# A change to a kernel

A Trainium2 kernel in Tile. Each change is traced through the code before it is run; then its result is given, and at the end why.

## The inputs

The reference program's inputs, by name, type and shape:

~~~text
x: float32 [32, 128, 128]
ctx_1024: float32 [32, 128, 128]
L0_attn_ddlerp_w: float32 [128, 128]
L0_attn_mix_r: float32 [128]
L0_attn_mix_k: float32 [128]
L0_attn_mix_v: float32 [128]
L0_attn_mix_g: float32 [128]
L0_attn_mix_w: float32 [128]
L0_attn_r_w: float32 [128, 128]
L0_attn_k_w: float32 [128, 128]
L0_attn_v_w: float32 [128, 128]
L0_attn_g_w: float32 [128, 128]
L0_attn_w_w: float32 [128, 128]
L0_attn_out_w: float32 [128, 128]
L0_attn_gn_weight: float32 [128]
L0_attn_gn_bias: float32 [128]
L0_xattn_wq_w: float32 [128, 1024]
L0_xattn_wq_b: float32 [1024]
L0_xattn_wk_w: float32 [128, 1024]
L0_xattn_wk_b: float32 [1024]
L0_xattn_wv_w: float32 [128, 1024]
L0_xattn_wv_b: float32 [1024]
L0_xattn_mk: float32 [1, 128, 1024]
L0_xattn_mv: float32 [1, 128, 1024]
L0_xattn_wo_w: float32 [1024, 128]
L0_xattn_wo_b: float32 [128]
L0_ffn_router_w: float32 [8, 128]
L0_ffn_w1: float32 [8, 512, 128]
L0_ffn_b1: float32 [8, 512]
L0_ffn_w2: float32 [8, 128, 512]
L0_ffn_b2: float32 [8, 128]
L1_attn_mask: int32 [2, 256]
L1_attn_Wq: float32 [128, 128]
L1_attn_Wk: float32 [128, 128]
L1_attn_Wv: float32 [128, 128]
L1_attn_gq: float32 [8]
L1_attn_bq: float32 [8]
L1_attn_gk: float32 [8]
L1_attn_bk: float32 [8]
L1_attn_Wo: float32 [128, 128]
L1_attn_bo: float32 [128]
L1_xattn_W_proj: float32 [128, 128]
L1_xattn_b_proj: float32 [128]
L1_ffn_weight: float32 [128, 128]
L1_ffn_bias: float32 [128]
L1_ffn_delta_w: float32 [128, 4]
L1_ffn_delta_act: float32 [1]
~~~

## The kernel

This version passes the check below. Parts that the changes do not touch are left out, as marked.

~~~python
import bisect
import heapq
import math
from contextlib import ExitStack
import numpy as np
import concourse.bass as bass
import concourse.tile as tile
from concourse import mybir
from concourse._compat import with_exitstack
from concourse.masks import make_identity
F32 = mybir.dt.float32
BF16 = mybir.dt.bfloat16
I32 = mybir.dt.int32
AF = mybir.ActivationFunctionType
ALU = mybir.AluOpType
AX = mybir.AxisListType
PSUM = bass.MemoryType.PSUM
P = 128
NB, T, D = 32, 128, 128
SIZES = (2, 2, 2, 4, 4, 4, 4, 4, 4, 2)
FIRST = tuple(sum(SIZES[:g]) for g in range(len(SIZES)))
NG = len(SIZES)
GB = max(SIZES)
assert sum(SIZES) == NB
H, DH = 16, 8
XH, XD = 16, 64
E, FF = 8, 512
NF = FF // P
# ... lines 29 to 31 left out
WINDOW = 64
COLS = {}
for _name, _n in (("mix_r", 1), ("mix_k", 1), ("mix_v", 1), ("mix_g", 1), ("mix_w", 1),
                  ("gn_w", 1), ("gn_b", 1), ("bq", 8), ("bk", 8),
                  ("bv", 8), ("gq", 1), ("lbq", 1), ("gk", 1), ("lbk", 1)):
    _at = sum(n for _, n in COLS.values())
# ... lines 38 to 50 stand in the diff
    def __init__(self, pool, tag, bufs, shape, name, dt=F32):
        self.pool, self.tag, self.bufs, self.shape, self.name, self.dt = pool, tag, bufs, shape, name, dt
        self.ap, self.left, self.held, self.follow = None, 0, False, []
    def __call__(self):
# ... lines 55 to 60 stand in the diff
    SWITCH, KEEP = 0.13, 0.0
    def __init__(self):
        self.ops, self.seen, self.at, self.size = [], {}, 0.0, 1.0
    def op(self, eng, weight, fn, r=(), w=(), land=0.0, at=None, mode=None):
        i = len(self.ops)
        deps, tiles = set(), []
        for keys, write in ((r, False), (w, True)):
            for key in keys:
                key, part = key if isinstance(key, tuple) and isinstance(key[0], (Ring, str)) else (key, None)
# ... lines 70 to 86 left out
        after = [[] for _ in range(n)]
# ... lines 88 to 97 left out
        turns, modes = {}, dict.fromkeys(engines)
# ... lines 99 to 108 left out
        given = dict.fromkeys(turns, 0)
# ... lines 110 to 177 left out
def decoder_kernel(ctx: ExitStack, tc: tile.TileContext, a: dict, out: bass.AP):
    nc = tc.nc
    vec, act, pool, pe, sync = nc.vector, nc.scalar, nc.gpsimd, nc.tensor, nc.sync
    const = ctx.enter_context(tc.tile_pool(name="const", bufs=1))
    ps_big = ctx.enter_context(tc.tile_pool(name="ps_big", bufs=2, space=PSUM))
    ps_one = ctx.enter_context(tc.tile_pool(name="ps_one", bufs=4, space=PSUM))
    loads = []
    layer0 = ExitStack()
    const0 = layer0.enter_context(tc.tile_pool(name="const0", bufs=1))
    def load(name, shape, src, at=0.0, pool=const):
        t = pool.tile(shape, F32, tag=name, name=name)
        loads.append((at, name, t, src))
        return t
    x = []
    xv = a["x"].rearrange("b t d -> t b d")
    ov = out.rearrange("b t d -> t b d")
    for g in range(NG):
        xg = const.tile([P, SIZES[g], D], F32, tag=f"x{g}", name=f"x{g}")
# ... lines 196 to 210 stand in the diff
    wproj = load("wproj", [P, 2, D], a["woT"].rearrange("(c p) n -> p c n", p=P), at=3)
    fw = load("fw", [P, D], a["fw"], at=3)
    fdw = load("fdw", [P, 4], a["fdw"], at=3)
    def col(name, i=0):
        at, n = COLS[name]
        assert i < n
        return cols[:, at + i : at + i + 1]
    def row(name):
        at, n = ROWS[name]
        return rows[:, at : at + n]
    ident = const.tile([P, P], F32, tag="ident", name="ident")
# ... lines 222 to 239 left out
    vec.scalar_tensor_tensor(out=cenp, in0=hmp.unsqueeze(1).to_broadcast([P, DH, H]),
                             scalar=-1.0 / DH, in1=ident.rearrange("p (d h) -> p d h", h=H),
                             op0=ALU.mult, op1=ALU.add)
    center = const.tile([P, H, DH], F32, tag="center", name="center")
    vec.scalar_tensor_tensor(out=center, in0=hm.unsqueeze(2).to_broadcast([P, H, DH]),
                             scalar=-1.0 / DH, in1=ident.rearrange("p (h d) -> p h d", d=DH),
                             op0=ALU.mult, op1=ALU.add)
# ... lines 247 to 259 left out
    pool.iota(rank, pattern=[[-1, E]], base=E, channel_multiplier=0,
              allow_small_or_imprecise_dtypes=True)
    ut = const.tile([P, P], BF16, tag="ut", name="ut")
    pool.memset(ut, 1.0)
    pool.affine_select(out=ut, in_=ut, pattern=[[1, P]], compare_op=ALU.is_ge, fill=0.0,
                       base=-1, channel_multiplier=-1)
    ones16 = const.tile([P, P], BF16, tag="ones16", name="ones16")
    pool.memset(ones16, 1.0)
# ... lines 268 to 281 stand in the diff
    vec.memset(half[:, 1:2], 0.5 * math.exp(-0.5))
    gn2 = const.tile([P, 2], F32, tag="gn2", name="gn2")
    vec.tensor_scalar_mul(gn2[:, 0:1], col("gn_w"), 0.5)
    vec.tensor_scalar_mul(gn2[:, 1:2], col("gn_b"), 0.5)
    bq8 = const.tile([P, 8], F32, tag="bq8", name="bq8")
# ... lines 287 to 291 left out
    plan = None
    def V(weight, fn, r=(), w=()):
        plan.op("DVE", weight, fn, r, w)
    def A(weight, fn, r=(), w=()):
        plan.op("ACT", weight, fn, r, w)
    def G(weight, fn, r=(), w=(), land=0.0):
        plan.op("POOL", weight, fn, r, w, land)
    def M(weight, fn, r=(), w=(), mode=None):
        plan.op("PE", weight, fn, r, w, mode=mode)
    def S(weight, fn, r=(), w=(), land=3.0):
        plan.op("SP", weight, fn, r, w, land)
    def big(name):
        return Ring(ps_big, "big", 2, [P, 2, 512], name)
    def one(shape, name):
        return Ring(ps_one, "one", 4, shape, name)
    def xk(g):
        return f"x{g}"
    small, work = None, None
    def sm(shape, tag, name, bufs=3, dt=F32):
        return Ring(small, tag, bufs, shape, name, dt)
    def wt(shape, tag, name, bufs=2, dt=F32):
        return Ring(work, tag, bufs, shape, name, dt)
    def statistics(g, tag):
        mv = sm([P, SIZES[g], 2], f"{tag}_mv", f"{tag}_mv{g}", 2)
        ve, rstd, off = (sm([P, SIZES[g]], f"{tag}_{n}", f"{tag}_{n}{g}", 2) for n in ("ve", "rstd", "off"))
# ... lines 317 to 322 left out
        size, plan.size = plan.size, 1.0
        for i in range(SIZES[g]):
            V(0.45, moments(i), [(xk(g), i)], [(mv, i)])
        plan.size = size
        V(0.3, lambda: vec.tensor_scalar_add(ve(), mv()[:, :, 1], LN_EPS), [mv], [ve])
        G(1.0, lambda: pool.tensor_tensor(rstd(), ve(), mhalf[:, 0:SIZES[g]], ALU.pow), [ve], [rstd])
        V(0.3, lambda: vec.scalar_tensor_tensor(out=off(), in0=mv()[:, :, 0], scalar=-1.0, in1=rstd(),
                                                op0=ALU.mult, op1=ALU.mult), [mv, rstd], [off])
# ... lines 331 to 341 stand in the diff
        def fn():
            for i in range(SIZES[g]):
                act.activation(xn()[:, i], x[g][:, i], AF.Identity, scale=rstd()[:, i : i + 1],
                               bias=off()[:, i : i + 1])
        A(1.95, fn, [xk(g), rstd, off], [xn])
# ... lines 347 to 361 left out
        for _ in range(3):
            E(4 * weight, step, [var], [y, t])
    def turn4(g, src, view, name):
        ps = one([P, SIZES[g], T], name)
# ... lines 366 to 370 left out
    def turned(g, src, view, name, tag, bufs=2):
        ps = turn4(g, src, view, f"{name}p")
        t = wt([P, SIZES[g], T], tag, name, bufs)
        A(0.6, lambda: act.copy(t(), ps()), [ps], [t])
        return t
# ... lines 376 to 379 left out
    def add_bias(g, name):
        G(1.27, lambda: pool.tensor_add(x[g], x[g], row(name).unsqueeze(1).to_broadcast([P, SIZES[g], D])),
          ["rows"], [xk(g)])
    def project(g, src, w, name, keys=()):
        y_ps = one([P, SIZES[g], D], name)
        def fn():
            for b in range(SIZES[g]):
# ... lines 387 to 393 stand in the diff
    def rwkv(g):
        start, n = plan.at, SIZES[g]
        early = g < 3
        def w(i):
            return rw[:, i, :]
        def ring(tag, name=None, bufs=1, shape=(P, SIZES[g], T)):
            return wt(list(shape), tag, f"{name or tag}{g}", bufs)
        xn = normal(g, "rw")
        xp = ring("xp", shape=(P, SIZES[g], T + 1))
        ps = turn4(g, xn, same, f"rw_xnp{g}")
# ... lines 404 to 415 left out
        dd = ring("dd")
# ... lines 417 to 421 left out
        dx, la, lb = ring("dx"), ring("la"), ring("lb")
# ... lines 423 to 483 left out
        plan.at = start + 0.2 + SIZES[g] / 5
# ... lines 485 to 497 left out
        rstd = sm([P, SIZES[g], H], "gn_rstd", f"gn_rstd{g}", 1)
# ... lines 499 to 509 left out
    def load_ctxT(g, tag):
        t = wt([P, SIZES[g], T], "ctxT", f"{tag}_ctxT{g}")
        S(0.5, lambda: sync.dma_start(out=t(), in_=a["ctxT"][:, FIRST[g] * T : (FIRST[g] + SIZES[g]) * T]
                                      .rearrange("p (b t) -> p b t", t=T)), [], [t])
        return t
    def value_bias():
# ... lines 516 to 524 stand in the diff
            for c in range(8):
                pe.matmul(ps(), rep()[:, c], wo[:, c], start=(c == 0), stop=(c == 7))
        M(2.05, fn, [rep, "wo"], [ps])
        V(0.3, lambda: vec.tensor_add(row("wo_b"), row("wo_b"), ps()), [ps], ["rows"])
    def xattn0(g):
        start, n = plan.at, SIZES[g]
        plan.at = start - 0.95
        cT = load_ctxT(g, "xa")
        plan.at = start - 1.5
        xn = normal(g, "xa")
        xnT = turned(g, xn, same, f"xa_xnT{g}", "xa_xnT", 1)
# ... lines 536 to 588 left out
        plan.at = start + n / 4
        y_ps = one([P, n, D], f"xy{g}")
# ... lines 591 to 593 left out
        size, plan.size = plan.size, 1.0
        for b in range(n):
            M(1.85, lambda b=b: out_proj(b), [*outs, "wo"], [(y_ps, b)])
        plan.size = size
        residual(g, y_ps)
    def slot(g, c, b0, q, k, sums):
        m = f"{g}_{c}_{b0}"
        sc = big(f"sc{m}")
# ... lines 602 to 610 left out
        nm = sm([P, 2, 2], "nm", f"nm{m}")
        V(1.22, lambda: vec.tensor_reduce(nm(), sc().rearrange("p j (b k) -> p j b k", k=2 * T), AX.X,
                                          ALU.max, negate=True), [sc], [nm])
        e = wt([P, 2, 2, 2, T], "e", f"e{m}", 3)
        eT = wt([P, 2, 2, 2, T], "eT", f"eT{m}", 3)
        for par in range(2):
            def exps(par=par):
                for b in range(2):
# ... lines 619 to 625 stand in the diff
                    for b in range(2):
                        pe.transpose(tr()[:, half, b], e()[:, par, b, half], ident)
            M(0.44, turn, [(e, par)], [tr])
            if par:
                A(0.6, lambda tr=tr: act.copy(eT()[:, 1], tr()), [tr], [(eT, 1)])
# ... lines 631 to 653 stand in the diff
                pe.matmul(lg_ps()[:, b], xnT()[:, b], rwt, start=True, stop=True)
        M(0.95, logits, [xnT, "rwt"], [lg_ps])
        def st(shape, tag, dt=F32):
            return sm(shape, tag, f"{tag}{g}", 2, dt)
# ... lines 658 to 671 stand in the diff
                                                op0=ALU.mult, op1=ALU.add), [hot1, lg], [rest])
        m2, hot2 = first_max(rest, 2)
# ... lines 674 to 703 stand in the diff
                plan.at = base + 0.1 * (2 * b + i)
                def scatter(b=b, i=i):
                    at = slots[:, i, b0 + b : b0 + b + 1]
                    pool.tensor_copy(at, place[:, i, b0 + b : b0 + b + 1])
# ... lines 708 to 829 stand in the diff
    NVX = 3
# ... lines 831 to 837 stand in the diff
                                                  start=True, stop=True), [t], [ps2])
            V(0.2, lambda w=w, ps2=ps2: vec.tensor_copy(w, ps2()), [ps2], ["wqkv"])
    vxs = []
    def pad_values():
# ... lines 842 to 849 left out
        xnT = turned(g, normal(g, "sa"), same, f"sa_xnT{g}", "xnT")
# ... lines 851 to 853 left out
        size, plan.size = plan.size, 1.0
# ... lines 855 to 860 left out
        plan.size = size
# ... lines 862 to 865 left out
        E, eng, size = (V, vec, 0.6) if g < LEAD else (G, pool, 1.0)
# ... lines 867 to 892 left out
        xnT = turned(g, normal(g, "wa"), same, f"wa_xnT{g}", "xnT")
        add_bias(g, "b_proj")
        return xnT, cT, hqs, vx, vkey, band
    def attention(m, b, qT, kT, headmask, vx, vkey, mask, o):
        n = plan.at
        plan.at = n - 1.2
        km = wt([P, 4, T], "km", f"km{m}")
# ... lines 900 to 916 left out
        for half in range(2):
            def sc(half=half):
                return scs[half]().rearrange("p j (h k) -> p (j h) k", k=T)
            plan.at = n - 1.2
            nm = sm([P, 8], "nm16", f"nm16_{m}_{half}")
            e = wt([P, 8, T], "e16", f"e16_{m}_{half}", 4)
            V(1.22, lambda nm=nm, sc=sc: vec.tensor_reduce(nm(), sc(), AX.X, ALU.max, negate=True),
# ... lines 924 to 930 stand in the diff
                tr = one([P, 4, T], f"tr16_{m}_{half}_{j}")
                def turn(j=j, tr=tr, e=e):
                    for i in range(4):
                        pe.transpose(tr()[:, i], e()[:, 4 * j + i], ident)
                M(0.44, turn, [e], [tr])
# ... lines 936 to 942 left out
        plan.at = n
# ... lines 944 to 949 left out
        M(0.44, turn_back, [avs], [ot])
        rs = sm([P, H], "rs16", f"rs16_{m}")
        def normalise():
            oh = ot().rearrange("p i (j c) -> p (i j) c", c=VP)
            vec.reciprocal(rs(), oh[:, :, DH])
# ... lines 955 to 963 stand in the diff
            vec.tensor_scalar_max(amax(), amax(), 1e-30)
            vec.tensor_single_scalar(amax().bitcast(I32), amax().bitcast(I32), 0x7F800000, ALU.bitwise_and)
            factor(scale(), amax())
            vec.reciprocal(inv(), scale())
        V(1.3 + 1.0 * w, scales, [src], [amax, scale, inv])
        def inverse():
            pool.tensor_mul(t(), view(src()), bc(inv(), 32))
            pool.tensor_scalar(t(), t(), 6.0, -6.0, ALU.min, ALU.max)
        G(3.6 * w, inverse, [src, inv], [t])
        def steps():
            vec.tensor_single_scalar(c().bitcast(I32), t().bitcast(I32), 0x7F800000, ALU.bitwise_and)
            vec.tensor_scalar(c(), c(), 1.0, 4.0, ALU.max, ALU.min)
        V(0.2 + 1.3 * w, steps, [t], [c])
        def rounds():
            vec.scalar_tensor_tensor(out=t(), in0=c(), scalar=RND, in1=t(), op0=ALU.mult, op1=ALU.add)
            vec.scalar_tensor_tensor(out=t(), in0=c(), scalar=-RND, in1=t(), op0=ALU.mult, op1=ALU.add)
        V(0.3 + 2.0 * w, rounds, [c], [t])
        G(2.5 * w, lambda: pool.tensor_mul(t(), t(), bc(scale(), 32)), [scale], [t])
        return t
    fwt = {}
    def ffn_weights():
        for name, src, n in (("fw_f", fdw, 4), ("fa_f", row("d_act"), 1)):
            f = fwt[name] = const.tile([P, n], F32, tag=name, name=name)
# ... lines 987 to 997 stand in the diff
        V(0.2, lambda: vec.tensor_copy(fwt["T"], ps()), [ps], ["fwqT"])
    def ffn(g):
        xn = normal(g, "ff")
        add_bias(g, "f_b")
# ... lines 1002 to 1008 left out
    plan = Plan()
    with tc.tile_pool(name="small0", bufs=1) as small, tc.tile_pool(name="work0", bufs=1) as work:
        for at, name, t, src in loads:
# ... lines 1012 to 1016 left out
        plan.at = -0.5
        value_bias()
        for g in range(NG):
            plan.at, plan.size = FIRST[g] / 4 - 1.7, SIZES[g] / 4
            rwkv(g)
            if g == 0:
                plan.at, plan.size = 0.3, 1.0
                clear()
            plan.at, plan.size = FIRST[g] / 4, SIZES[g] / 4
# ... lines 1026 to 1043 stand in the diff
            jobs += [("sa", g + 1)] * (g + 1 < NG) + [("wa", g)]
# ... lines 1045 to 1051 stand in the diff
            o = wt([P, SIZES[g], H, DH], "o16", f"{tag}_o{g}")
            plan.size = 1.0
            for b in range(SIZES[g]):
                plan.at = n
# ... lines 1056 to 1065 left out
def _layout(i):
# ... lines 1067 to 1069 left out
    rw = [f["L0_attn_ddlerp_w"].T] + [across(f[f"L0_attn_{n}_w"]).T for n in "kgw"]
    rw += [across(f["L0_attn_out_w"].T), f["L0_attn_r_w"].T, f["L0_attn_v_w"].T]
    c = {f"mix_{m}": f[f"L0_attn_mix_{m}"] for m in "rkvgw"}
    c |= {"gn_w": across(f["L0_attn_gn_weight"]), "gn_b": across(f["L0_attn_gn_bias"]),
# ... lines 1074 to 1080 stand in the diff
        "ctx": f["ctx_1024"],
        "ctxT": f["ctx_1024"].reshape(NB * T, D).T,
# ... lines 1083 to 1088 stand in the diff
        "mkT": f["L0_xattn_mk"][0].T,
        "mv": f["L0_xattn_mv"][0],
        "wo": f["L0_xattn_wo_w"],
        "routerT": f["L0_ffn_router_w"].T,
# ... lines 1093 to 1116 left out
~~~

## The check

Each version is built for the chip and then run in the instruction-level simulator with its race detector on. The run must end, and the outputs must be finite and agree with the reference within bounds. A version can fail by a data race, a semaphore race, a deadlock, NaN or inf, wrong values, a read of memory that it has not written, or a refusal by the build. The simulator fills memory that was never written with NaN and refuses most reads of bytes that still belong to an earlier tile. Tile gives a tile its slot at its first write; tiles of one tag take their slots in the order in which the code first writes them, while other ready work may be reordered; a deadlock over slots is found when the kernel is built.

## Change 1, to the kernel above

~~~diff
--- before.py
+++ after.py
@@ -38,13 +38,16 @@
     COLS[_name] = (_at, _n)
 NCOL = sum(n for _, n in COLS.values())
 ROWS = {}
-for _name, _n in (("bv", XH * XD), ("wo_b", D), ("bo", D), ("b_proj", D), ("f_b", D), ("d_act", 1)):
+for _name, _n in (("wo_b", D), ("bo", D), ("b_proj", D), ("f_b", D), ("d_act", 1)):
     _at = sum(n for _, n in ROWS.values())
     ROWS[_name] = (_at, _n)
 NROW = sum(n for _, n in ROWS.values())
 CAP = NB * T
 BLK = 2 * P
 NBLK = (2 * CAP + E * (BLK - 1)) // BLK
+BLK1 = (2 * FIRST[-1] * T - E * (BLK - 1)) // BLK
+LEVELS = CAP // BLK
+ROW = D + 4
 RW_DD, RW_K, RW_G, RW_W, RW_OUT, RW_R, RW_V = range(7)
 NRW = 7
 class Ring:
@@ -55,6 +58,8 @@
         if self.ap is None:
             self.ap = self.pool.tile(self.shape, self.dt, tag=self.tag, bufs=self.bufs, name=self.name)
         return self.ap
+class Given:
+    space = None
 class Plan:
     HANDOVER = {("PE", "ACT"): 0.2, ("PE", "DVE"): 0.2, ("DVE", "PE"): 0.13, ("DVE", "ACT"): 0.17,
                 ("DVE", "POOL"): 0.2, ("ACT", "DVE"): 0.07, ("ACT", "POOL"): 0.15, ("POOL", "DVE"): 0.05}
@@ -196,15 +201,15 @@
         x.append(xg)
     for g in range(NG):
         loads.append((FIRST[g] / 4 - 1.9, f"x{g}", x[g], xv[:, FIRST[g] : FIRST[g] + SIZES[g], :]))
-    rw = load("rw", [P, NRW, D], a["rw"], at=-1.89, pool=const0)
+    rw = load("rw", [P, NRW, D], a["rw"], at=-1.89)
     cols = const.tile([P, NCOL], F32, tag="cols", name="cols")
     sync.dma_start(out=cols, in_=a["cols"])
-    wk = load("wk", [P, XH * XD], a["wk"], at=-1.0, pool=const0)
-    wv = load("wv", [P, XH * XD], a["wv"], at=-0.97, pool=const0)
-    wq = load("wq", [P, XH * XD], a["wq"], at=-0.98, pool=const0)
+    wk = load("wk", [P, XH * XD], a["wk"], at=-1.0)
+    wv = load("wv", [P, XH * XD], a["wv"], at=-0.97)
+    wq = load("wq", [P, XH * XD], a["wq"], at=-0.98)
     rows = load("rows", [P, NROW], a["rows"].partition_broadcast(P), at=-0.96)
-    mkT = load("mkT", [P, 8, T], a["mkT"].rearrange("(c p) m -> p c m", p=P), at=-0.95, pool=const0)
-    mvx = load("mvx", [P, XH, XD], a["mv"].rearrange("p (h d) -> p h d", d=XD), at=-0.94, pool=const0)
+    mkT = load("mkT", [P, 8, T], a["mkT"].rearrange("(c p) m -> p c m", p=P), at=-0.95)
+    mvx = load("mvx", [P, XH, XD], a["mv"].rearrange("p (h d) -> p h d", d=XD), at=-0.94)
     wo = load("wo", [P, 8, D], a["wo"].rearrange("(c p) n -> p c n", p=P), at=-0.93, pool=const0)
     rwt = load("rwt", [P, E], a["routerT"], at=0.9, pool=const0)
     wqkv = load("wqkv", [P, 3 * D], a["wqkvT"], at=3)
@@ -268,14 +273,31 @@
     region = const.tile([P, 1, E], F32, tag="region", name="region")
     pool.iota(region, pattern=[[CAP, E]], base=0, channel_multiplier=0,
               allow_small_or_imprecise_dtypes=True)
-    blkno = const.tile([1, NBLK, 1], F32, tag="blkno", name="blkno")
-    pool.iota(blkno, pattern=[[1, NBLK]], base=0, channel_multiplier=0,
+    level = const0.tile([P, LEVELS + 1, E], F32, tag="level", name="level")
+    pool.iota(level, pattern=[[1, LEVELS + 1], [0, E]], base=-1, channel_multiplier=0,
+              allow_small_or_imprecise_dtypes=True)
+    expert = const0.tile([P, LEVELS + 1, E], F32, tag="expert", name="expert")
+    pool.iota(expert, pattern=[[0, LEVELS + 1], [1, E]], base=0, channel_multiplier=0,
+              allow_small_or_imprecise_dtypes=True)
+    begins = const0.tile([P, LEVELS + 1, E], F32, tag="begins", name="begins")
+    pool.iota(begins, pattern=[[BLK, LEVELS + 1], [CAP, E]], base=-BLK - E * CAP, channel_multiplier=0,
+              allow_small_or_imprecise_dtypes=True)
+    ones = const0.tile([P, (LEVELS + 1) * E], F32, tag="ones", name="ones")
+    pool.memset(ones, 1.0)
+    turn_no = const0.tile([P, 1], F32, tag="turn_no", name="turn_no")
+    pool.iota(turn_no, pattern=[[0, 1]], base=1, channel_multiplier=1,
+              allow_small_or_imprecise_dtypes=True)
+    token = const0.tile([P, NB], F32, tag="token", name="token")
+    pool.iota(token, pattern=[[T, NB]], base=1, channel_multiplier=1,
               allow_small_or_imprecise_dtypes=True)
     dram = ctx.enter_context(tc.tile_pool(name="dram", bufs=1, space=bass.MemoryType.DRAM))
-    xreg = dram.tile([E * CAP, D], F32, tag="xreg", name="xreg")
-    yblk = dram.tile([NBLK * BLK, D], F32, tag="yblk", name="yblk")
+    xreg = dram.tile([E * CAP + BLK, ROW], F32, tag="xreg", name="xreg")
+    ytok = dram.tile([1 + 2 * NB * T + NBLK * BLK, D], F32, tag="ytok", name="ytok")
+    nobody = const.tile([P, NBLK, 2], F32, tag="nobody", name="nobody")
+    pool.iota(nobody, pattern=[[BLK, NBLK], [P, 2]], base=1 + 2 * NB * T, channel_multiplier=1,
+              allow_small_or_imprecise_dtypes=True)
     spill = {n: dram.tile([P, GB * T], F32, tag=f"spill_{n}", name=f"spill_{n}") for n in "vr"}
-    zero = const0.tile([P, 512], F32, tag="zero", name="zero")
+    zero = const.tile([P, 4 * ROW], F32, tag="zero", name="zero")
     pool.memset(zero, 0.0)
     half = const.tile([P, 2], F32, tag="half", name="half")
     vec.memset(half[:, 0:1], 0.5)
@@ -331,11 +353,11 @@
         return rstd, off
     def normal(g, tag, bufs=1):
         rstd, off = statistics(g, tag)
-        xn = wt([P, SIZES[g], D], f"{tag}_xn", f"{tag}_xn{g}", bufs)
+        xn = wt([P, SIZES[g], ROW if tag == "moe" else D], f"{tag}_xn", f"{tag}_xn{g}", bufs)
         if tag in ("rw", "xa", "moe"):
             def scale():
                 for i in range(SIZES[g]):
-                    pool.tensor_scalar(xn()[:, i], x[g][:, i], rstd()[:, i : i + 1], off()[:, i : i + 1],
+                    pool.tensor_scalar(xn()[:, i, 0:D], x[g][:, i], rstd()[:, i : i + 1], off()[:, i : i + 1],
                                        ALU.mult, ALU.add)
             G(2.0, scale, [xk(g), rstd, off], [xn])
             return xn
@@ -387,7 +409,7 @@
                 pe.matmul(y_ps()[:, b], src()[:, b], w, start=True, stop=True)
         M(1.0, fn, [src, *keys], [y_ps])
         residual(g, y_ps)
-    sel = const0.tile([P, DH, DH, H], F32, tag="sel", name="sel")
+    sel = const.tile([P, DH, DH, H], F32, tag="sel", name="sel")
     for j in range(DH):
         pool.tensor_copy(sel[:, j], ident.rearrange("p (h j) -> p j h", j=DH)[:, j].unsqueeze(1)
                          .to_broadcast([P, DH, H]))
@@ -516,9 +538,10 @@
         ps = one([P, D], "bv_ps")
         bk = cols[:, COLS["bk"][0] : COLS["bk"][0] + 8]
         V(1.2, lambda: vec.tensor_sub(mkT, mkT, bc(bk, T)), [], ["mkT"])
-        rep = wt([P, 8, T], "e", "bv_rep", 3)
+        bvr, rep = wt([P, XH * XD], "e", "bv_row", 3), wt([P, 8, T], "e", "bv_rep", 3)
+        S(1.3, lambda: sync.dma_start(out=bvr(), in_=a["bvrow"].partition_broadcast(P)), [], [bvr], 2.2)
         V(1.2, lambda: vec.tensor_sub(mvx.rearrange("p h d -> p (h d)"), mvx.rearrange("p h d -> p (h d)"),
-                                      row("bv")), ["rows"], ["mvx"])
+                                      bvr()), [bvr], ["mvx"])
         at = COLS["bv"][0]
         G(2.0, lambda: pool.tensor_copy(rep(), bc(cols[:, at : at + 8], T)), [], [rep])
         def fn():
@@ -619,7 +642,7 @@
                     act.activation(e()[:, par, b], sc()[:, par, b * 2 * T : (b + 1) * 2 * T]
                                    .rearrange("p (c k) -> p c k", k=T), AF.Exp, bias=nm()[:, par, b : b + 1],
                                    accum_out=sums()[:, b0 + b, par : par + 1])
-            A(1.37, exps, [sc, nm], [(e, par), (sums, (par, b0))])
+            A(1.37, exps, [sc, nm], [(e, par), (sums, (par, b0)), ("exp", (m, par))])
             tr = one([P, 2, 2, T], f"tr{m}_{par}")
             def turn(par=par, tr=tr):
                 for half in range(2):
@@ -631,23 +654,28 @@
             else:
                 V(0.68, lambda tr=tr: vec.tensor_copy(eT()[:, 0], tr()), [tr], [(eT, 0)])
         return eT
-    wgt = const.tile([P, NB, 2], F32, tag="wgt", name="wgt")
     slots = const.tile([P, 2, NB], I32, tag="slots", name="slots")
     place = const.tile([P, 2, NB], F32, tag="place", name="place")
-    hots = const.tile([P, 2, NB, E], F32, tag="hots", name="hots")
+    code = const.tile([P, NBLK], F32, tag="code", name="code")
+    tab = const.tile([1, 2, NBLK], I32, tag="tab", name="tab")
     taken = const.tile([P, NB + 1, E], BF16, tag="taken", name="taken")
     pool.memset(taken[:, 0], 0.0)
     def clear():
         for e in range(E):
             S(5.0, lambda e=e: sync.dma_start(
                 out=xreg[e * CAP : (e + 1) * CAP, :].rearrange("(p r) d -> p (r d)", p=P)
-                .rearrange("p (a n) -> p a n", n=512),
-                in_=zero.unsqueeze(1).to_broadcast([P, CAP * D // P // 512, 512])), [("scan", (1 + e // 4, 2 * (e % 4)))], [("xzero", e)], 3.0)
+                .rearrange("p (a n) -> p a n", n=4 * ROW),
+                in_=zero.unsqueeze(1).to_broadcast([P, CAP // P // 4, 4 * ROW])),
+              [("scan", (1 + e // 4, 2 * (e % 4)))], [("xzero", e)], 3.0)
+        S(0.5, lambda: sync.dma_start(
+            out=xreg[E * CAP :, :].rearrange("(p r) d -> p (r d)", p=P), in_=zero[:, 0 : BLK // P * ROW]),
+          [("scan", (2, 7))], [("xzero", E)], 3.0)
     scattered = []
     def route(g):
         b0 = FIRST[g]
         xn = normal(g, "moe")
-        xnT = turned(g, xn, same, f"moe_xnT{g}", "moe_xnT", 1)
+        xnT = turned(g, xn, lambda t: t[:, :, 0:D], f"moe_xnT{g}", "moe_xnT", 1)
+        G(0.12, lambda: pool.tensor_copy(xn()[:, :, D + 3], token[:, b0 : b0 + SIZES[g]]), [], [(xn, 3)])
         lg_ps = one([P, SIZES[g], E], f"lg_ps{g}")
         def logits():
             for b in range(SIZES[g]):
@@ -658,14 +686,16 @@
         lg, rest = st([P, SIZES[g], E], "lg"), st([P, SIZES[g], E], "rest")
         V(0.2, lambda: vec.tensor_copy(lg(), lg_ps()), [lg_ps], [lg])
         def first_max(src, i):
-            m, km, hot = st([P, SIZES[g]], f"m{i}"), st([P, SIZES[g]], f"km{i}"), st([P, SIZES[g], E], f"hot{i}")
+            m, hot = st([P, SIZES[g]], f"m{i}"), st([P, SIZES[g], E], f"hot{i}")
+            def km():
+                return xn()[:, :, D + 2]
             def fn():
                 vec.tensor_reduce(m(), src(), AX.X, ALU.max)
                 vec.tensor_tensor(hot(), src(), bc(m(), E), ALU.is_equal)
                 vec.tensor_mul(hot(), hot(), rank.to_broadcast([P, SIZES[g], E]))
                 vec.tensor_reduce(km(), hot(), AX.X, ALU.max)
                 vec.tensor_tensor(hot(), hot(), bc(km(), E), ALU.is_equal)
-            V(0.9, fn, [src], [m, km, hot])
+            V(0.9, fn, [src], [m, (xn, 2), hot])
             return m, hot
         m1, hot1 = first_max(lg, 1)
         V(0.2, lambda: vec.scalar_tensor_tensor(out=rest(), in0=hot1(), scalar=-3e38, in1=lg(),
@@ -674,30 +704,28 @@
         th = st([P, SIZES[g]], "th")
         V(0.2, lambda: vec.tensor_sub(th(), m1(), m2()), [m1, m2], [th])
         A(0.25, lambda: act.activation(th(), th(), AF.Tanh, scale=0.5), [], [th])
-        wa, wb = wgt[:, b0 : b0 + SIZES[g], 0], wgt[:, b0 : b0 + SIZES[g], 1]
         def weights():
-            vec.tensor_scalar(wa, th(), 0.5, 0.5, ALU.mult, ALU.add)
-            vec.tensor_scalar(wb, th(), -0.5, 0.5, ALU.mult, ALU.add)
-        V(0.4, weights, [th], [("wgt", g)])
+            vec.tensor_scalar(xn()[:, :, D], th(), 0.5, 0.5, ALU.mult, ALU.add)
+            vec.tensor_scalar_mul(xn()[:, :, D + 1], th(), -1.0)
+        V(0.4, weights, [th], [(xn, 0)])
         both = st([P, SIZES[g], E], "both", BF16)
         def count():
             vec.tensor_add(both(), hot1(), hot2())
             for b in range(SIZES[g]):
                 vec.tensor_add(taken[:, b0 + b + 1], taken[:, b0 + b], both()[:, b])
-        V(0.8, count, [hot1, hot2], ["taken", both])
+        V(0.8, count, [hot1, hot2] + [f"taken{g - 1}"] * (g > 0), [f"taken{g}", both])
         pl_ps = one([P, SIZES[g], E], f"pl_ps{g}")
         def places():
             pe.matmul(pl_ps(), ut, both(), start=True, stop=False)
             pe.matmul(pl_ps(), ones16, taken[:, b0 : b0 + SIZES[g]], start=False, stop=True)
-        M(0.3, places, [both, "taken"], [pl_ps])
+        M(0.3, places, [both, f"taken{g}"], [pl_ps])
         pl = st([P, SIZES[g], E], "pl")
         V(0.2, lambda: vec.tensor_add(pl(), pl_ps(), region.to_broadcast([P, SIZES[g], E])), [pl_ps], [pl])
         for i, hot in enumerate((hot1, hot2)):
             def find(i=i, hot=hot):
-                vec.tensor_copy(hots[:, i, b0 : b0 + SIZES[g]], hot())
                 vec.tensor_mul(hot(), hot(), pl())
                 vec.tensor_reduce(place[:, i, b0 : b0 + SIZES[g]], hot(), AX.X, ALU.add)
-            V(0.6, find, [pl], [hot, ("hots", (g, i)), ("place", (g, i))])
+            V(0.4, find, [pl], [hot, ("place", (g, i))])
         base = plan.at
         for b in range(SIZES[g]):
             for i in range(2):
@@ -708,122 +736,188 @@
                     d = pool.indirect_dma_start(
                         out=xreg, out_offset=bass.IndirectOffsetOnAxis(ap=at, axis=0),
                         in_=xn()[:, b], in_offset=None)
-                    tc.declare_no_dep(d.ins, group="scatter", reason="rows of their own")
+                    for group in ("scatter", "fetches"):
+                        tc.declare_no_dep(d.ins, group=group, reason="rows of their own")
                     tc.add_to_no_dep_group("scatter", d.ins)
-                    scattered.append(d.ins)
+                    scattered.append((g, d.ins))
                 plan.size = 1.0
                 G(1.25, scatter, [xn, ("place", (g, i)), "xzero"], [("xreg", (g, b, i)), ("slots", (g, b, i))], 2.5)
-    def block_table():
-        n_ps = one([P, E], "n_ps")
-        M(0.2, lambda: pe.matmul(n_ps(), ones16, taken[:, NB], start=True, stop=True), ["taken"], [n_ps])
-        tab = const.tile([1, 2, NBLK], I32, tag="tab", name="tab")
+    def wait_for(d, instructions):
+        for i in instructions:
+            tc.add_manual_dep(d.ins, i.name, mybir.DependencyInfo(
+                mybir.DependencyClass.Sync, mybir.DependencyReason.DATA), reason="all its rows are there")
+    state = {}
+    def block_table(second):
+        n = FIRST[-1] if not second else NB
+        line = [P, LEVELS + 1, E]
+        key = f"tab{int(second)}"
+        n_ps = one([P, E], f"{key}_n")
+        M(0.2, lambda: pe.matmul(n_ps(), ones16, taken[:, n], start=True, stop=True), [f"taken{NG - 1 if second else NG - 2}"], [n_ps])
         def st(shape, tag, dt=F32):
-            return const.tile(shape, dt, tag=tag, name=tag)
-        end = st([P, 1, E + 1], "end")
-        def blocks():
-            nb_i = st([P, E], "nb_i", I32)
-            vec.tensor_scalar_add(nb_i, n_ps(), BLK - 1.0)
-            vec.tensor_single_scalar(nb_i, nb_i, BLK.bit_length() - 1, ALU.arith_shift_right)
-            vec.memset(end[:, :, 0:1], 0.0)
-            vec.tensor_copy(end[:, 0, 1:], nb_i)
-            for e in range(1, E):
-                vec.tensor_add(end[:, :, e + 1 : e + 2], end[:, :, e + 1 : e + 2], end[:, :, e : e + 1])
-            ends = end[0:1, :, 1:].to_broadcast([1, NBLK, E])
-            past = st([1, NBLK, E], "past")
-            vec.tensor_tensor(past, blkno.to_broadcast([1, NBLK, E]), ends, ALU.is_ge)
-            ex = st([1, NBLK], "ex")
-            vec.tensor_reduce(ex, past, AX.X, ALU.add)
-            vec.tensor_scalar_min(ex, ex, E - 1.0)
-            vec.tensor_mul(past, past, ends)
-            first = st([1, NBLK], "first")
-            vec.tensor_reduce(first, past, AX.X, ALU.max)
-            vec.tensor_sub(first, blkno[:, :, 0], first)
-            vec.tensor_scalar_mul(first, first, float(BLK))
-            vec.scalar_tensor_tensor(out=first, in0=ex, scalar=float(CAP), in1=first, op0=ALU.mult, op1=ALU.add)
-            vec.tensor_scalar_mul(ex, ex, float(P))
-            vec.tensor_copy(tab[:, 0], first)
-            vec.tensor_copy(tab[:, 1], ex)
-        V(4.5, blocks, [n_ps], ["tab", "end"])
-        def results():
-            move = st([P, 1, E], "move")
-            vec.tensor_scalar_mul(move, end[:, :, 0:E], float(BLK))
-            vec.tensor_sub(move, move, region)
-            hv = hots.rearrange("p i b e -> p (i b) e")
-            vec.tensor_mul(hv, hv, move.to_broadcast([P, 2 * NB, E]))
-            by = st([P, 2 * NB], "by")
-            vec.tensor_reduce(by, hv, AX.X, ALU.add)
-            vec.tensor_add(by, by, place.rearrange("p i b -> p (i b)"))
-            vec.tensor_copy(slots.rearrange("p i b -> p (i b)"), by)
-        V(2.5, results, ["end", "hots", "place"], ["slots", "hots"])
-        return tab
-    def expert_block(j, tab):
+            return const0.tile(shape, dt, tag=f"{key}_{tag}", name=f"{key}_{tag}")
+        def blocks_of(name, more):
+            t, f = st([P, E], f"{name}i", I32), st([P, 1, E], name)
+            vec.tensor_scalar_add(t, n_ps(), more)
+            vec.tensor_single_scalar(t, t, BLK.bit_length() - 1, ALU.arith_shift_right)
+            vec.tensor_copy(f[:, 0], t)
+            return f
+        valid, count, hit = (sm(line, f"tab_{t}", f"{key}_{t}", 1) for t in ("valid", "count", "hit"))
+        col = st([P, 3], "col")
+        def find():
+            lv = level[:, 1:]
+            if not second:
+                state["full"] = full = blocks_of("full", 0.0)
+                state["taken"] = st([P, LEVELS, E], "taken")
+                vec.memset(valid()[:, 0:1], 0.0)
+                vec.tensor_tensor(valid()[:, 1:], lv, full.to_broadcast([P, LEVELS, E]), ALU.is_lt)
+            else:
+                full, some = state["full"], blocks_of("some", BLK - 1.0)
+                v, w = valid()[:, 1:], hit()[:, 1:]
+                vec.tensor_tensor(valid()[:, 0:1], some, full, ALU.is_gt)
+                vec.tensor_tensor(v, lv, some.to_broadcast([P, LEVELS, E]), ALU.is_lt)
+                vec.tensor_sub(v, v, state["taken"])
+                vec.tensor_tensor(w, lv, full.to_broadcast([P, LEVELS, E]), ALU.is_equal)
+                vec.tensor_mul(w, w, valid()[:, 0:1].to_broadcast([P, LEVELS, E]))
+                vec.tensor_sub(v, v, w)
+                vec.scalar_tensor_tensor(out=begins[:, 0:1], in0=full, scalar=float(BLK), in1=begins[:, 1:2],
+                                         op0=ALU.mult, op1=ALU.add)
+            vec.tensor_tensor_scan(count().rearrange("p k e -> p (k e)"), ones,
+                                   valid().rearrange("p k e -> p (k e)"), 0.0, ALU.mult, ALU.add)
+            if not second:
+                vec.scalar_tensor_tensor(out=state["taken"], in0=count()[:, 1:], scalar=float(BLK1), in1=valid()[:, 1:],
+                                         op0=ALU.is_le, op1=ALU.mult)
+            vec.scalar_tensor_tensor(out=hit(), in0=count(), scalar=turn_no[:, 0:1], in1=valid(),
+                                     op0=ALU.is_equal, op1=ALU.mult)
+            for i, of in enumerate((begins, expert)):
+                vec.tensor_mul(count(), hit(), of)
+                vec.tensor_reduce(col[:, i : i + 1], count(), AX.XY, ALU.add)
+            vec.tensor_scalar_add(col[:, 0:1], col[:, 0:1], float(E * CAP))
+            vec.tensor_scalar(col[:, 2:3], col[:, 1:2], -1.0, float(E), ALU.mult, ALU.add)
+            vec.tensor_scalar_mul(col[:, 1:2], col[:, 1:2], float(P))
+        V(5.5, find, [n_ps, f"{key}_first"], [valid, count, hit, f"{key}_col"])
+        wide = wt([P, 3, P], "raw", f"{key}_wide", 2)
+        V(0.6, lambda: [vec.tensor_scalar_mul(wide()[:, i], ident, col[:, i : i + 1]) for i in range(3)],
+          [f"{key}_col"], [wide])
+        ps = one([P, 3, P], f"{key}_ps")
+        M(0.7, lambda: pe.matmul(ps().rearrange("p i n -> p (i n)"), ones[:, 0:P], wide().rearrange("p i n -> p (i n)"),
+                                 start=True, stop=True), [wide], [ps])
+        j0, n = (BLK1, NBLK - BLK1) if second else (0, BLK1)
+        def keep():
+            vec.tensor_copy(tab[:, :, j0 : j0 + n], ps()[0:1, 0:2, 0:n])
+            vec.tensor_copy(code[:, j0 : j0 + n], ps()[:, 2, 0:n])
+        V(0.5, keep, [ps], [key])
+    given = Given()
+    def turns(tag, tiles, j):
+        r = Ring(given, tag, len(tiles), None, f"{tag}{j}")
+        r.ap = tiles[j % len(tiles)]
+        return r
+    def parts(t, n, width):
+        return [t[:, i * 2 * width : (i + 1) * 2 * width].rearrange("p (c d) -> p c d", d=width) for i in range(n)]
+    w_tiles = [wk, wq, wv, mkT.rearrange("p c m -> p (c m)"), mvx.rearrange("p h d -> p (h d)")]
+    w_keys = ["wk", "wq", "wv", "mkT", "mvx"]
+    b_tiles = [const.tile([P, NF + D], F32, tag=f"wb{i}", name=f"wb{i}") for i in range(5)]
+    xr_tiles = parts(sel.rearrange("p j k h -> p (j k h)"), 3, ROW) + parts(zero, 2, ROW)
+    yr_tiles = parts(rw.rearrange("p i n -> p (i n)"), 3, D)
+    results = []
+    BLK_AT = [0.04]
+    def expert_block(j, first):
         def wished(blocks):
-            plan.at = (j + blocks) / NBLK - 3
-        wished(-3)
-        wts = wt([P, 2 * FF + NF + D], "wts", f"wts{j}", 6)
-        xr = wt([P, 2, D], "xr", f"xr{j}", 6)
-        def fetch():
-            row0 = sync.value_load(tab[0:1, 0, j : j + 1], min_val=0, max_val=E * CAP - BLK)
-            wrow = sync.value_load(tab[0:1, 1, j : j + 1], min_val=0, max_val=(E - 1) * P)
-            sync.dma_start(out=wts(), in_=a["wexp"][bass.ds(wrow, P), :])
-            d = sync.dma_start(out=xr(), in_=xreg[bass.ds(row0, BLK), :].rearrange("(c p) d -> p c d", p=P))
-            if j == 0:
-                for s in scattered:
-                    tc.add_manual_dep(d.ins, s.name, mybir.DependencyInfo(
-                        mybir.DependencyClass.Sync, mybir.DependencyReason.DATA), reason="all rows are there")
-        S(1.2, fetch, ["tab", "xreg"], [wts, xr], 4.0)
+            plan.at = first + (j + blocks) * BLK_AT[0]
+        wished(-4)
+        w, wb, xr = turns("wts", w_tiles, j), turns("wb", b_tiles, j), turns("xr", xr_tiles, j)
+        key = f"tab{int(j >= BLK1)}"
+        def fetch_weights():
+            row = sync.value_load(tab[0:1, 1, j : j + 1], min_val=0, max_val=(E - 1) * P)
+            sync.dma_start(out=w(), in_=a["wexp"][bass.ds(row, P), 0 : 2 * FF])
+            sync.dma_start(out=wb(), in_=a["wexp"][bass.ds(row, P), 2 * FF :])
+        S(1.2, fetch_weights, [key], [w, wb] + w_keys[j : j + 1], 4.0)
+        def fetch_rows():
+            row = sync.value_load(tab[0:1, 0, j : j + 1], min_val=0, max_val=E * CAP)
+            d = sync.dma_start(out=xr(), in_=xreg[bass.ds(row, BLK), :].rearrange("(c p) d -> p c d", p=P))
+            there = [i for g, i in scattered if g < NG - 1 or j >= BLK1]
+            if j < BLK1:
+                tc.declare_no_dep(d.ins, group="scatter", keep=there, reason="rows of other blocks")
+                tc.add_to_no_dep_group("fetches", d.ins)
+            if j in (0, BLK1):
+                wait_for(d, there)
+        S(1.0, fetch_rows, [key] + [("xreg", (g, b, i)) for g in range(NG - 1 if j < BLK1 else NG)
+                                    for b in range(SIZES[g]) for i in range(2)], [xr], 3.5)
+        wished(-0.6)
         tr = one([P, 2, P], f"xr_ps{j}")
         def turn():
             for c in range(2):
-                pe.transpose(tr()[:, c], xr()[:, c], ident)
-        wished(-0.6)
+                pe.transpose(tr()[:, c], xr()[:, c, 0:D], ident)
         M(0.24, turn, [xr], [tr])
-        xT = wt([P, 2, P], "xT", f"xT{j}")
+        xT = tiles_of("xT", j, [P, 2, P])
         V(0.42, lambda: vec.tensor_copy(xT(), tr()), [tr], [xT])
-        hT = wt([P, NF, BLK], "eT16", f"hT{j}", 4)
+        which, spare, to, wgt, at = (sm([P, 2], f"bk_{n}", f"bk_{n}{j}", 3, dt) for n, dt in
+                                          (("which", F32), ("none", F32), ("to", F32), ("wgt", F32), ("at", I32)))
+        def whose():
+            vec.tensor_scalar(which(), xr()[:, :, D + 2], code[:, j : j + 1], None, ALU.is_equal)
+            vec.scalar_tensor_tensor(out=to(), in0=which(), scalar=float(NB * T), in1=xr()[:, :, D + 3],
+                                     op0=ALU.mult, op1=ALU.add)
+            vec.scalar_tensor_tensor(out=spare(), in0=to(), scalar=0.0, in1=nobody[:, j],
+                                     op0=ALU.is_equal, op1=ALU.mult)
+            vec.tensor_add(to(), to(), spare())
+            vec.tensor_mul(wgt(), which(), xr()[:, :, D + 1])
+            vec.tensor_add(wgt(), wgt(), xr()[:, :, D])
+        V(1.0, whose, [xr, key], [which, spare, to, wgt])
+        hT = tiles_of("hT", j, [P, NF, BLK])
         h_ps = big(f"h_ps{j}")
         def hid(f):
             return h_ps()[:, f % 2, f // 2 * BLK : (f // 2 + 1) * BLK]
         y_ps = one([P, 2, D], f"moe_y{j}")
         for f in range(NF):
             wished((0.0, 0.1, 0.5, 0.6)[f])
-            M(0.44, lambda f=f: pe.matmul(hid(f), wts()[:, f * P : (f + 1) * P],
+            M(0.44, lambda f=f: pe.matmul(hid(f), w()[:, f * P : (f + 1) * P],
                                          xT().rearrange("p c t -> p (c t)"), start=True, stop=True),
-              [wts, xT], [(h_ps, f % 2)])
-            A(0.47, lambda f=f: act.activation(hT()[:, f], hid(f), AF.Gelu,
-                                               bias=wts()[:, 2 * FF + f : 2 * FF + f + 1]),
-              [(h_ps, f % 2), wts], [(hT, f)])
+              [w, xT], [(h_ps, f % 2)])
+            A(0.47, lambda f=f: act.activation(hT()[:, f], hid(f), AF.Gelu, bias=wb()[:, f : f + 1]),
+              [(h_ps, f % 2), wb] + ["exp"] * (j < BLK1), [(hT, f), ("gelu", (j, f))])
         for c in range(2):
             def second(c=c):
                 for f in range(NF):
                     pe.matmul(y_ps()[:, c], hT()[:, f, c * P : (c + 1) * P],
-                              wts()[:, FF + f * P : FF + (f + 1) * P], start=(f == 0), stop=(f == NF - 1))
+                              w()[:, FF + f * P : FF + (f + 1) * P], start=(f == 0), stop=(f == NF - 1))
             wished(1.3 + 0.5 * c)
-            M(0.93, second, [hT, wts], [(y_ps, c)])
-        yr = wt([P, 2, D], "yr", f"yr{j}", 4)
-        V(0.42, lambda: vec.tensor_add(yr(), y_ps(), wts()[:, 2 * FF + NF :].unsqueeze(1).to_broadcast([P, 2, D])),
-          [y_ps, wts], [yr])
-        S(0.5, lambda: sync.dma_start(out=yblk[j * BLK : (j + 1) * BLK, :].rearrange("(c p) d -> p c d", p=P),
-                                      in_=yr()), [yr], [("yblk", j)])
+            M(0.93, second, [hT, w], [(y_ps, c)])
+        yr = turns("yr", yr_tiles, j)
+        def result():
+            vec.tensor_add(yr(), y_ps(), wb()[:, NF:].unsqueeze(1).to_broadcast([P, 2, D]))
+            for c in range(2):
+                vec.tensor_scalar_mul(yr()[:, c], yr()[:, c], wgt()[:, c : c + 1])
+        V(0.9, result, [y_ps, wb, wgt], [yr] + ["rw"] * (j < 3))
+        for c in range(2):
+            def scatter(c=c):
+                pool.tensor_copy(at()[:, c : c + 1], to()[:, c : c + 1])
+                d = pool.indirect_dma_start(
+                    out=ytok, out_offset=bass.IndirectOffsetOnAxis(ap=at()[:, c : c + 1], axis=0),
+                    in_=yr()[:, c], in_offset=None)
+                for group in ("results", "loads"):
+                    tc.declare_no_dep(d.ins, group=group, reason="places of their own")
+                tc.add_to_no_dep_group("results", d.ins)
+                results.append((j, d.ins))
+            G(1.25, scatter, [yr, to], [("ytok", (j, c)), (at, c)], 2.5)
     def combine(g):
-        plan.size = 1.0
-        for b in range(SIZES[g]):
+        blocks = BLK1 + E if FIRST[g] + SIZES[g] <= 4 else NBLK
+        plan.size = SIZES[g] / 4
+        y2 = wt([P, 2, SIZES[g], D], "y2", f"y2_{g}", 2)
+        def fetch():
+            need = [i for j, i in results if j < blocks]
             for i in range(2):
-                at = FIRST[g] + b
-                yg = wt([P, D], "yg", f"yg{at}_{i}", 8)
-                G(1.0, lambda i=i, at=at, yg=yg: pool.indirect_dma_start(
-                    out=yg(), out_offset=None, in_=yblk,
-                    in_offset=bass.IndirectOffsetOnAxis(ap=slots[:, i, at : at + 1], axis=0)),
-                  ["slots", "yblk"], [yg], 2.5)
-                if g < LEAD:
-                    V(0.36, lambda i=i, at=at, yg=yg, b=b: vec.scalar_tensor_tensor(
-                        out=x[g][:, b], in0=yg(), scalar=wgt[:, at, i : i + 1], in1=x[g][:, b],
-                        op0=ALU.mult, op1=ALU.add), [yg], [(xk(g), b)])
-                    continue
-                def weigh(i=i, at=at, yg=yg, b=b):
-                    pool.tensor_scalar(yg(), yg(), wgt[:, at, i : i + 1], None, ALU.mult)
-                    pool.tensor_add(x[g][:, b], x[g][:, b], yg())
-                G(0.6, weigh, [], [yg, (xk(g), b)])
+                row = 1 + i * NB * T + FIRST[g] * T
+                d = sync.dma_start(out=y2()[:, i], in_=ytok[row : row + SIZES[g] * T, :]
+                                   .rearrange("(b t) d -> t b d", t=T))
+                if blocks < NBLK:
+                    tc.declare_no_dep(d.ins, group="results", keep=need, reason="other tokens' places")
+                    tc.add_to_no_dep_group("loads", d.ins)
+                wait_for(d, need)
+        S(0.8, fetch, [("ytok", (j, c)) for j in range(BLK1, blocks) for c in range(2)], [y2], 3.0)
+        for i in range(2):
+            if g < LEAD:
+                V(0.69, lambda i=i: vec.tensor_add(x[g], x[g], y2()[:, i]), [y2], [xk(g)])
+            else:
+                G(1.3, lambda i=i: pool.tensor_add(x[g], x[g], y2()[:, i]), [y2], [xk(g)])
     LEAD = 2
     RG = 4
     VP = 32
@@ -831,7 +925,7 @@
     def centre_qk():
         for i in range(2):
             w = wqkv[:, i * D : (i + 1) * D]
-            ps, t, ps2 = one([P, P], f"wc_t{i}"), wt([P, P], "wc", f"wc{i}"), one([P, P], f"wc_m{i}")
+            ps, t, ps2 = one([P, P], f"wc_t{i}"), wt([P, P], "la", f"wc{i}", 1), one([P, P], f"wc_m{i}")
             M(0.2, lambda w=w, ps=ps: pe.transpose(ps(), w, ident), ["wqkv"], [ps])
             V(0.2, lambda ps=ps, t=t: vec.tensor_copy(t(), ps()), [ps], [t])
             M(0.3, lambda t=t, ps2=ps2: pe.matmul(ps2(), t(), center.rearrange("p h d -> p (h d)"),
@@ -924,7 +1018,7 @@
               [scs[half]], [nm])
             V(1.22, lambda nm=nm, sc=sc, e=e: vec.tensor_add(e(), sc(), bc(nm(), T)), [scs[half], nm], [e])
             plan.at = n - 0.5
-            A(1.06, lambda e=e: act.activation(e(), e(), AF.Exp), [], [e])
+            A(1.06, lambda e=e: act.activation(e(), e(), AF.Exp), ["gelu"], [e])
             eT = wt([P, 8, T], "eT16", f"eT16_{m}_{half}", 4)
             eTs.append(eT)
             for j in range(2):
@@ -955,9 +1049,9 @@
             vec.tensor_mul(o()[:, b], oh[:, :, 0:DH], bc(rs(), DH))
         V(0.55, normalise, [ot], [rs, (o, b)])
     RND = 0.5 * 1.5 * 2.0**23
-    def quantise(src, view, nblk, factor, tag, n):
+    def quantise(src, view, nblk, factor, tag, n, tags=None):
         amax, scale, inv = (sm([P, nblk], f"{tag}_{k}", f"{tag}_{k}{n}", 2) for k in ("amax", "scale", "inv"))
-        t, c = (wt([P, nblk, 32], f"{tag}_{k}", f"{tag}_{k}{n}", 1) for k in "tc")
+        t, c = (wt([P, nblk, 32], tags[k] if tags else f"{tag}_{k}", f"{tag}_{k}{n}", 1) for k in "tc")
         w = nblk / 32
         def scales():
             vec.tensor_reduce(amax(), view(src()), AX.X, ALU.max, apply_absolute_value=True)
@@ -987,11 +1081,12 @@
             def factor(f=f, src=src):
                 act.activation(f, src, AF.Tanh, scale=4.0)
                 act.activation(f, f, AF.Exp, scale=0.5 * math.log(2.0))
-            A(0.6, factor, [], [name])
+            A(0.6, factor, ["rows", "fdw"], [name, ("exp", name)])
             V(0.2, lambda f=f: vec.tensor_scalar_mul(f, f, 0.25), [], [name])
-        src = wt([P, 4, 32], "fw_src", "fw_src", 1)
-        V(0.2, lambda: vec.tensor_copy(src().rearrange("p n k -> p (n k)"), fw), ["fw_f"], [src])
-        w_q = quantise(src, same, 4, lambda o, i: vec.tensor_mul(o, i, fwt["fw_f"]), "fwq", "")
+        src = wt([P, 4, 32], "dx", "fw_src", 1)
+        V(0.2, lambda: vec.tensor_copy(src().rearrange("p n k -> p (n k)"), fw), ["fw_f", "fw"], [src])
+        w_q = quantise(src, same, 4, lambda o, i: vec.tensor_mul(o, i, fwt["fw_f"]), "fwq", "",
+                       {"t": "lb", "c": "dd"})
         ps = one([P, P], "fwq_ps")
         M(0.2, lambda: pe.transpose(ps(), w_q().rearrange("p n k -> p (n k)"), ident), [w_q], [ps])
         fwt["T"] = const.tile([P, P], F32, tag="fwqT", name="fwqT")
@@ -1026,18 +1121,28 @@
             xattn0(g)
             plan.at, plan.size = (FIRST[g] + SIZES[g]) / 4 + 0.1, SIZES[g] / 4
             route(g)
-        plan.at, plan.size = NB / 4 + 0.2, 1.0
-        tab = block_table()
+        plan.at, plan.size = FIRST[-1] / 4 + 0.1, 1.0
+        centre_qk()
+        ffn_weights()
+        plan.at = FIRST[-1] / 4 + 0.25
+        block_table(False)
+        plan.at = NB / 4 + 0.2
+        block_table(True)
+        def tiles_of(name, j, shape):
+            return wt(shape, ("la", "lb")[j % 2], f"xT{j}", 1) if name == "xT" else wt(shape, "eT", f"hT{j}", 3)
+        for j in range(BLK1):
+            expert_block(j, NB / 4 + 0.15)
         with tc.manual_schedule(engines=engines):
             plan.run()
     layer0.close()
     plan = Plan()
     with tc.tile_pool(name="small1", bufs=1) as small, tc.tile_pool(name="work1", bufs=1) as work:
-        for j in range(NBLK):
-            expert_block(j, tab)
-        plan.at = -1
-        ffn_weights()
-        centre_qk()
+        def tiles_of(name, j, shape):
+            return wt(shape, "xT", f"xT{j}") if name == "xT" else wt(shape, "eT16", f"hT{j}", 4)
+        BLK_AT[0] = 0.5
+        for j in range(BLK1, NBLK):
+            expert_block(j, -NBLK * BLK_AT[0] - 8)
+        plan.at = -12
         pad_values()
         jobs = [("sa", 0)]
         for g in range(NG):
@@ -1045,7 +1150,7 @@
         n = 0
         for i, (tag, g) in enumerate(jobs):
             if tag == "sa":
-                plan.at = n - 8
+                plan.at = n - 12 if g < LEAD else n - 8
                 combine(g)
             plan.at, plan.size = n - 4, SIZES[g] / 4
             got = (prepare_sa if tag == "sa" else prepare_wa)(g, i)
@@ -1074,7 +1179,7 @@
           "bq": f["L0_xattn_wq_b"], "bk": f["L0_xattn_wk_b"],
           "bv": f["L0_xattn_wv_b"], "gq": np.tile(f["L1_attn_gq"], H), "lbq": np.tile(f["L1_attn_bq"], H),
           "gk": np.tile(f["L1_attn_gk"], H), "lbk": np.tile(f["L1_attn_bk"], H)}
-    r = {"bv": f["L0_xattn_wv_b"], "wo_b": f["L0_xattn_wo_b"], "bo": f["L1_attn_bo"],
+    r = {"wo_b": f["L0_xattn_wo_b"], "bo": f["L1_attn_bo"],
          "b_proj": f["L1_xattn_b_proj"], "f_b": f["L1_ffn_bias"], "d_act": f["L1_ffn_delta_act"]}
     got = {
         "x": f["x"],
@@ -1083,6 +1188,7 @@
         "rw": np.stack(rw, axis=1),
         "cols": np.concatenate([c[n].reshape(-1, P).T for n in COLS], axis=1),
         "rows": np.concatenate([r[n].reshape(-1) for n in ROWS]),
+        "bvrow": f["L0_xattn_wv_b"],
         "wq": f["L0_xattn_wq_w"],
         "wk": f["L0_xattn_wk_w"],
         "wv": f["L0_xattn_wv_w"],
~~~

### Trace

1. Hunks in order.
- `ROWS` loses `bv`; `BLK1`, `LEVELS`, `ROW` and `Given` are new.
- `rw`, `wk`, `wv`, `wq`, `mkT`, `mvx`, `sel`, `zero` move from `const0` to `const`.
- New constants: `level`, `expert`, `begins`, `ones`, `turn_no`, `token`, `nobody`. `xreg` has 132-wide rows plus 256 spare rows, and `ytok` replaces `yblk`.
- The moe `xn` gets four extra columns. `value_bias` loads `bvrow` into tag `e`.
- `exps` writes an `exp` key. `clear` covers the spare rows.
- `route` stores weights, second-choice rank and token in the row.
- `block_table` runs twice. `expert_block` reuses const tiles, and its results are scattered.
- `combine` does plain loads. `wc`, `fw_src` and the quantise tiles borrow `la`, `dx`, `lb`, `dd`.
- Expert blocks 0 to BLK1-1 run in phase 0, the rest in phase 1.

2. Constants. `FIRST[-1]` = 30. `BLK1` = (7680 - 2040)//256 = 22. `NBLK` = (8192 + 2040)//256 = 39. `LEVELS` = 16. Full blocks after 30 batches number at least (7680 - 8·255)/256, so at least 22; every phase-0 block is therefore full. The sum of ceilings is at most 39, so phase 1 needs at most 17, which is 39 - 22.

3. First table. `level[:, 1:]` is 0..15. `valid` row 0 is zeroed and rows 1 to 16 mark level < full. The scan computes 1·state + valid, level-major over 136 entries. Partition p matches count p+1, so `hit` has at most one 1. `begins[:, 1:]` = level·256 + e·4096 - 32768, and `+ E*CAP` restores the row. No hit gives 32768, the spare zero rows, and code 8 with expert 0. The `value_load` bound of `E*CAP` plus 256 rows is exactly the height of `xreg`.

4. Second table. Does it repeat or skip a block? `v` = (level < some) - taken - (level == full where some > full), and row 0 supplies that removed block, at full·256. With full = 2 and some = 4, both full blocks taken: row 0 gives level 2, `v` leaves level 3. Each block occurs once. `hit()[:, 1:]` is written before it is used as `w`. The two calls share `tab_*` tags with bufs 1, and the second also needs `taken9`. The second `find` follows the first through those tags, so the unwritten key `tab1_first` leaves no gap there.

5. Spreading the table. `wide` is diagonal, and `ones` times it puts `col[n]` on every partition. The output is 384 fp32, 1536 bytes, inside one bank. `tab` takes row 0 and `code` takes all partitions. Columns 0..21 go to the first part, and columns 0..16 to 22..38. PE reads SBUF, DVE reads one PSUM input: legal.

6. Row contents. `rank` is 8 - e. `first_max` runs twice on column D+2, so the second choice's rank remains; `code` is `E - expert`, the same scale. First choice: weight 0.5 + 0.5·th. Second choice: that plus -th, which is 0.5 - 0.5·th. Token is b·128 + t + 1. The destination is token, or token + 4096 for the second choice, matching `1 + i*NB*T + FIRST[g]*T`. A zero row yields `to` = 0 and takes its own `nobody` row, the last being 1 + 8192 + 38·256 + 255, inside `ytok`. Indices in one scatter are unique, which the Trainium skill's DMA engine page requires. All columns D..D+3 of `xn` are written before the scatter, which reads the whole `xn`.

7. Zeroing. 32 rows per partition × 132 = 4224 = 8 × 528, matching `CAP // P // 4` pieces of `4 * ROW`. The spare rows use 2·132 columns. Scatters read the whole `xzero` key, so all nine clears are emitted first.

8. Removed DRAM dependencies. Can a phase-0 fetch overlap the scatter of group 9? Fetches 0..21 read full blocks filled by groups 0..8, and group 9 takes later places. For groups 0..8 the `keep=there` list stays, and block 0 waits explicitly on each such scatter; later fetches follow that wait on the SP sequencer. All were emitted because `fetch_rows` reads their `xreg` keys. In phase 1 the fetches declare nothing away.

9. Early `combine`. Groups 0 and 1 wait for blocks below 22 + 8 = 30. Their 512 tokens per expert lie in levels 0 and 1 at most. Full blocks there are among the first 16 in level-major order, hence within 22. Partial ones are row 0 of the second table, at most eight, so in blocks 22..29. `wait_for(d, need)` covers them; remaining scatters hit other rows. Groups from 2 onward keep every dependency.

10. Reused tiles. `wk`, `wq`, `wv`, `mkT`, `mvx` hold 1024 columns, equal to `2 * FF`; the first trip writes their key (`w_keys[j : j + 1]`). `yr` takes 3·256 = 768 of the 896 columns of `rw`, with the key `rw` for j < 3. `xr` uses 792 of the 1024 columns of `sel` and all 528 of `zero`. After the first trips, j = 5 onwards (j = 3 onwards for `yr`) reuses the same tiles, and Tile tracks those accesses since the tile itself is shared.

11. Is `sel` overwritten before `rwkv` has read it? No `sel` key stands on `fetch_rows`, and if that fetch were emitted first, Tile would order the later reader after the overwrite, giving wrong values. The fetch requires `tab0` and every scatter of group 8, and has priority 8.15 - 0.16 = 7.99. `rwkv(9)`, the last, starts at 7.5 - 1.7 = 5.8, before even `route(8)` at 7.6 and the table at 7.75. The readers of `sel` are in lines left out: a remaining doubt. For `zero`, the `xzero` chain puts every clear before the fetch.

12. Tags. `xT` alternates `la` and `lb`, each bufs 1, 256 columns; `hT` is 1024 columns in `eT`, bufs 3, as the attention users have. `wc0` and `wc1` take turns in `la`; each is consumed by its matmul before the other is needed. `fw_src` and quantise free `dx`, `lb`, `dd`. `wide` uses tag `raw`, whose other users are not printed.

13. Gelu and exp. Phase-0 Gelu reads all `exp` keys; phase-1 Exp reads all `gelu` keys. No Gelu depends on a later Exp, so no cycle appears. `ffn_weights` now reads `rows`, `fdw`, `fw` in the plan that loads them.

14. Space. Phase 1 gains about 33 KB of const and 8 KB of `y2`, but loses six `wts` (27.7 KB), `xr`, `yr`, `yg` (about 14 KB), `hots` and the `bv` row. Phase 0 grows by a few KB against 6 KB removed. The total cannot be formed.

15. Weighing. Arithmetic, bounds and waits agree throughout. The riskiest access is the fetch into `sel`, held back by `[key] + [("xreg", (g, b, i)) ...` and its late priority; failing that, wrong values would follow. The forecast is a pass.

Verdict before the run: it passes the check (chance of passing: 77 in 100).

### Result

The version produced NaN or inf.

~~~text
NonfiniteError: ytok_154 has 1152 nan elements, 1.7578125%
~~~

## Trying a fix

The message counts 1152 NaN elements, 1.7578125% of 65536: nine rows of 128 in a 512-row view of `ytok`. That is the `y2` load of a group of four batches, finding rows that no result scatter wrote. In `block_table` the counting matmul is a lambda that looks up `taken[:, n]` only when the plan runs. By then `j0, n = (BLK1, NBLK - BLK1) if second else (0, BLK1)` has rebound `n`, so the tables count 22 and 17 batches, not 30 and 32. Blocks cover every row of batches 0 to 16, but beyond those only what rounding or `full` adds. Group 5, batches 14 to 17, is likely the first caught. The repair must give the matmul its own `n`; `keep` rightly uses the later one. The other printed late-run functions show no such rebinding.

~~~diff
--- before.py
+++ after.py
@@ -753,5 +753,5 @@
         key = f"tab{int(second)}"
         n_ps = one([P, E], f"{key}_n")
-        M(0.2, lambda: pe.matmul(n_ps(), ones16, taken[:, n], start=True, stop=True), [f"taken{NG - 1 if second else NG - 2}"], [n_ps])
+        M(0.2, lambda n=n: pe.matmul(n_ps(), ones16, taken[:, n], start=True, stop=True), [f"taken{NG - 1 if second else NG - 2}"], [n_ps])
         def st(shape, tag, dt=F32):
             return const0.tile(shape, dt, tag=f"{key}_{tag}", name=f"{key}_{tag}")
~~~

The default argument fixes `n` at 30 and 32 when the operation is recorded. The matmul then agrees with its keys `taken8` and `taken9`: 22 full blocks exist for phase 0, and at most 17 remain, so every token's two rows get written. No tile, space or key changes. What remains is a fault behind the first one: later groups' loads and the final comparison have not been reached with right tables. That risk looks small, so a pass is expected. Chance of passing: 87 in 100.

The patched version passed the check.

The run confirms the cause and the cure: with `n=n` bound, both tables count the intended batches and every check passes, in the simulator only, since the patched version was not run on a chip. The patch adds no key and gives up no part of the change; `keep` still reads the later `n`, as it should. That group 5 was the first caught stays likely, not shown. The try's sentence that blocks cover every row of batches 0 to 16 holds only where no expert's `some` falls below its `full`: there `vec.tensor_sub(v, v, state["taken"])` yields -1, the running count steps back, and the block of another turn can be lost. Whether the data had such an expert is not shown.

## Why change 1 failed

A Python closure reads a variable of its enclosing function when it is called, not when it is made; a default argument is evaluated when it is made. Before the change the count read `taken[:, NB]`, and `NB` is a module constant that no printed line rebinds. The two-pass table put a local in its place. By the code a chip would be harmed too: `combine` would add whatever DRAM held to `x`.

The trace in hindsight. Steps 2 and 4 took the counts as those after 30 and 32 batches, reading `n = FIRST[-1] if not second else NB` as the value the matmul uses. Step 5 recorded the column ranges 0..21 and 0..16 correctly, but did not notice that `j0, n = ...` assigns a name which an earlier lambda still has to read.

The printed code shows the deferral: ring tiles are called as `n_ps()` inside functions, `plan.run()` follows later, and other deferred functions bind their loop values, as in `lambda f=f:` and `def scatter(c=c)`. The matmul lambda bound nothing.

Step 2's claim that every phase-0 block is full rests on those counts. From 22 batches at most 22 full blocks exist, and the bound guarantees only 15. Step 8's "Fetches 0..21 read full blocks" rests on the same counts: a turn for which no full block is left reads the spare zero rows. Its argument about the scatter of group 9 still holds. Step 4's "Each block occurs once" is false in the failing version: beside those blocks the second table adds at most eight, one per expert, so at most 30 blocks get a turn, while 8192 choices need at least 32.

Step 9's cover of groups 0 and 1 was argued from the same counts, but batches 0 to 3 lie inside both wrong counts, and the run does not show that cover broken. Step 15's "Arithmetic, bounds and waits agree throughout" was false because of the wrong counts. The doubt about `sel` in step 11 did not decide the run, and the patched version passes with those lines as they were.

To carry over. Where a kernel queues closures to run later, check for each free variable whether its name is assigned again between the making of the closure and its call, and redo the arithmetic with the value that the name holds at the call.
